# A change to a kernel

A Trainium2 kernel in raw Bass. Each change is traced through the code before it is run; then its result is given, and at the end why.

## The inputs

From the reference program:

~~~python
kernel_name = 'mk_adj_resnorm_d2_adj_r2_eb8da8'
~~~

The reference program's inputs, by name, type and shape:

~~~text
x: float32 [5120, 64]
adj: float32 [5120, 5120]
L0_gnn_W_u: float32 [64, 64]
L0_gnn_diag_u: float32 [2048]
L0_gnn_par_u: float32 [2]
L0_gnn_W_i: float32 [64, 64]
L0_gnn_diag_i: float32 [3072]
L0_gnn_par_i: float32 [2]
L0_gnn_ln_gamma: float32 [64]
L0_gnn_ln_beta: float32 [64]
L1_gnn_weight: float32 [4, 64, 64]
L1_gnn_bias: float32 [64]
~~~

## The kernel

This version passes the check below. Parts that the changes do not touch are left out, as marked.

~~~python
from contextlib import ExitStack
import concourse.bass as bass
from concourse import mybir
F32 = mybir.dt.float32
BF16 = mybir.dt.bfloat16
ALU = mybir.AluOpType
ACT = mybir.ActivationFunctionType
AX = mybir.AxisListType.X
P = 128
H = 64
PH = 2 * H
Q32 = 32
BANK = 512
PW = 256
PB = PW // P
NQ = P // Q32
EPS = 1e-5
RAW = 4
TURNED = 2
# ... lines 20 to 22 left out
DMA = 16
def resnorm_chebyshev(nc, x, adj, W_u, diag_u, par_u, W_i, diag_i, par_i, gamma, beta, weight, bias, out):
    N = adj.shape[0]
    NU = diag_u.shape[0]
    NB = N // P
    NG = N // BANK
    NJ = N // PW
    GB = BANK // P
    NS = NG // 2
# ... lines 32 to 35 left out
    with ExitStack() as ctx:
        def sb(name, shape, dt=F32):
            return ctx.enter_context(nc.sbuf_tensor(name, shape, dt))
        def sem(name):
            return ctx.enter_context(nc.semaphore(name))
# ... lines 41 to 44 left out
        at = 2 * panel_size
# ... lines 46 to 48 left out
        sums1 = shared[:, 0:N]
        sums2 = shared[:, N:2 * N]
        norm_squares = [shared[:, N + n * BANK:N + (n + 1) * BANK] for n in range(NS)]
        norm_terms = [shared[:, N + (NS + n) * BANK:N + (NS + n + 1) * BANK] for n in range(NS)]
        at = 2 * N
        r_start = shared[:, at:at + NB * H].rearrange("p (k f) -> p k f", f=H)
        at += NB * H
        p_turned = shared[0:H, at:at + BANK]
# ... lines 57 to 59 left out
        terms = sb("terms", [P, NB, 3 * H])
        xq = sb("xq", [P, NB, H])
        tile_size = GB * BANK
        raw_base = sb("raw", [P, RAW * tile_size])
        turned_base = sb("turned", [P, TURNED * tile_size])
        raw = [raw_base[:, k * tile_size:(k + 1) * tile_size] for k in range(RAW)]
        turned = [turned_base[:, k * tile_size:(k + 1) * tile_size] for k in range(TURNED)]
        more = [shared[:, at + k * tile_size:at + (k + 1) * tile_size] for k in range(MORE_RAW + MORE_TURNED)]
        raw += more[:MORE_RAW]
        turned += more[MORE_RAW:]
        ident = sb("ident", [P, P])
# ... lines 71 to 73 left out
        zeros = sb("zeros", [P, BANK], BF16)
# ... lines 75 to 77 left out
        scratch = sb("scratch", [P, 4, BANK])
        at_turned = [scratch[:, 2 + k, :] for k in range(AT)]
        squares = sb("squares", [P, BANK])
        stats = sb("stats", [P, 3, 2 * GB])
        w_pair = sb("w_pair", [P, 2, PH])
# ... lines 83 to 85 left out
        diag = sb("diag", [P, NB])
        w = sb("w", [P, 4, H])
        w_sums1 = sb("w_sums1", [P, H])
        w_sums2 = sb("w_sums2", [P, H])
        w_sums3 = sb("w_sums3", [P, H])
        w_p = sb("w_p", [H, H])
        rows = sb("rows", [P, 3, H])
        bias_column = sb("bias_column", [P, 1])
        banks = [ctx.enter_context(nc.psum_tensor(f"bank{i}", [P, BANK], F32)) for i in range(8)]
        h_bank = banks[0:NS]
        t_bank = banks[5]
        turn_bank = banks[6:8]
        sum_bank = banks[6:8]
        back_bank = banks[5]
        odd_bank = banks[4]
        pt_bank = banks[4]
        o_bank = banks[3]
# ... lines 103 to 116 left out
        seg_loaded = [[sem(f"seg_loaded{k}_{s}") for s in range(NS)] for k in range(2)]
# ... lines 118 to 129 left out
        h_turned = sem("h_turned")
        y_copied = sem("y_copied")
        normed = sem("normed")
        dve_step = sem("dve_step")
        pool_step = sem("pool_step")
        var_made = sem("var_made")
        root_made = sem("root_made")
        w_cleared = sem("w_cleared")
        raw_loaded = [sem(f"raw_loaded{k}") for k in range(RAW + MORE_RAW)]
        tile_turned = sem("tile_turned")
        tile_used = sem("tile_used")
# ... lines 141 to 146 stand in the diff
        weights_made = sem("weights_made")
        xq_step = sem("xq_step")
        pt_turned = sem("pt_turned")
        pt_copied = sem("pt_copied")
        o_summed = sem("o_summed")
        o_copied = sem("o_copied")
        out_summed = sem("out_summed")
        out_taken = sem("out_taken")
        out_made = sem("out_made")
        out_stored = [sem(f"out_stored{k}") for k in range(2)]
        SEGS = [NS - 1 - k for k in range(NS)]
        DOWN = [NG - 1 - k for k in range(NG)]
        TILED = NS - 1
# ... lines 160 to 166 stand in the diff
        END3 = [sum(g + 1 for g in ROWS3[:i + 1]) for i in range(NG)]
        PAIR = 2 * NG
        first_rows = [(g, DOWN[k + i]) for k in range(0, NG, 2) for g in range(2) for i in range(2)]
# ... lines 170 to 177 stand in the diff
                slot = n % count
                before = T2 // base if slot < base else 0
# ... lines 180 to 186 stand in the diff
            return a.rearrange("p (k o) -> p k o", o=1).to_broadcast([P, count, H])
        def quarter(a, g, q):
            return a[BANK * g + P * q:BANK * g + P * (q + 1), :].rearrange("(c j) f -> j c f", j=Q32)
        def chunk_order(a):
            return a.rearrange("p (q c j) -> p c q j", q=NQ, j=Q32)
        def split(a):
            return a.rearrange("p (c q j) -> p c q j", q=NQ, j=Q32)
        block = ctx.enter_context(nc.Block())
        @block.sync
        def _(sp):
            sp.dma_start(diag_rows[0:UB, :], diag_u.rearrange("(b p) -> b p", p=P)).then_inc(consts_loaded, DMA)
            sp.dma_start(diag_rows[UB:NB, :], diag_i.rearrange("(b p) -> b p", p=P)).then_inc(consts_loaded, DMA)
            sp.dma_start(e[:, :, :], x.rearrange("(b p) f -> p b f", p=P)).then_inc(x_loaded, DMA)
            sp.wait_ge(w_cleared, 1)
            for k, a in enumerate((W_u, W_i)):
                for half in range(2):
                    rows_of = slice(H * half, H * (half + 1))
                    sp.dma_start(w_pair[rows_of, k, rows_of], a).then_inc(consts_loaded, DMA)
            for k, a in enumerate((par_u, par_i)):
                sp.dma_start(par[:, 2 * k:2 * k + 2], a.rearrange("(o n) -> o n", o=1).to_broadcast([P, 2]))\
                    .then_inc(consts_loaded, DMA)
            seg_rows = adj.rearrange("(s b p) c -> s p b c", p=P, b=SB)
            block_rows = adj.rearrange("(b i) c -> i b c", i=Q32)
            tile_rows = adj.rearrange("(g b i) c -> g i b c", b=BANK // Q32, i=Q32)
            def load_tile(slot, last, first_block, column):
                if last is not None:
                    sp.wait_ge(tile_turned, last + 1 + RAW)
                for q in reversed(range(NQ)):
                    sp.dma_start(raw[slot][Q32 * q:Q32 * (q + 1), :].rearrange("p (b c) -> p b c", c=P),
                                 block_rows[:, bass.ds(first_block, BANK // Q32), column + P * q:column + P * (q + 1)])\
                        .then_inc(raw_loaded[slot], DMA)
            def load_layer0_tile(k, last, column):
                if last is not None:
                    sp.wait_ge(tile_turned, last + 1 + RAW)
                for q in range(NQ):
                    sp.dma_start(raw[k][Q32 * q:Q32 * (q + 1), :].rearrange("p (b c) -> p b c", c=P),
                                 tile_rows[2 * SEGS[k] + 1][:, :, bass.ds(column + P * q, P)])\
                        .then_inc(raw_loaded[k], DMA)
            def load_panel(slot, uses, column, tiles=(), first=False):
                for k, s in enumerate(SEGS):
                    if k < TILED:
                        sp.wait_ge(seg_done, (uses * 2 + slot) * TILED + (k + 1))
                    elif not first:
                        sp.wait_ge(low_made, uses * 2 + (slot - 1))
                    sp.dma_start(panels[slot][:, s * SB:(s + 1) * SB, :], seg_rows[s][:, :, bass.ds(column, PW)])\
                        .then_inc(seg_loaded[slot][s], DMA)
                    if tiles and k in (1, 3):
                        load_layer0_tile(*tiles[k // 2])
            load_panel(0, 0, 0, first=True)
            load_panel(1, 0, PW, [(0, None, 0), (1, None, 0)], first=True)
            with sp.Fori(2, NJ // 2 + 1) as pair:
                end = sp.snap(pair * BANK)
                for slot in range(2):
                    load_panel(slot, pair - 1, end + (slot - 2) * PW,
                               [((2 * slot + 2 + n) % RAW, (pair - 1) * TILED + (2 * slot - 2 + n - RAW),
                                 end + (slot - 2) * BANK) for n in range(2)])
            for n in range(2, TILED):
                load_layer0_tile(n, T1 - TILED + n - RAW, (NG - 1) * BANK)
            for n, (g, c) in enumerate(first_rows):
                load_tile(n % RAW, T1 + n - RAW, g * (BANK // Q32), c * BANK)
            with sp.Fori(1, NG // 2) as two:
                for n in range(PAIR):
                    load_tile(n % RAW, two * PAIR + (T1 + n - RAW), (two * 2 + n // NG) * (BANK // Q32), DOWN[n % NG] * BANK)
            for n, (g, c) in enumerate(late_tiles):
                slot, _, last = late_slots(n)[0:3]
                load_tile(slot, last, g * (BANK // Q32), c * BANK)
        @block.gpsimd
        def _(pool):
            nc.gpsimd.memset(ident[:, :], 0.0).then_inc(pool_step, 1)
            nc.gpsimd.memset(both[:, :], 0.0).then_inc(pool_step, 1)
            pool.wait_ge(pool_step, 2)
            nc.gpsimd.affine_select(out=ident[:, :], in_=ident[:, :], compare_op=ALU.not_equal, fill=1.0,
# ... lines 259 to 264 left out
            nc.gpsimd.memset(zeros[:, :], 0.0).then_inc(zeroed, 1)
            pool.wait_ge(t_ready, 1)
            for k, a in enumerate((gamma, beta, bias)):
                pool.dma_start(rows[:, k, :], a.rearrange("(o f) -> o f", o=1).to_broadcast([P, H]))\
                    .then_inc(late_loaded, DMA)
            for k in range(2):
                pool.dma_start(w[H * k:H * (k + 1), :, :], weight.rearrange("k i o -> i k o"))\
                    .then_inc(late_loaded, DMA)
            for g in range(NG):
                for q in range(NQ):
                    pool.dma_start(xq[Q32 * q:Q32 * (q + 1), g * GB:(g + 1) * GB, :], quarter(x, g, q))\
                        .then_inc(xq_loaded, DMA)
            nc.gpsimd.memset(terms[:, :, H:3 * H], 0.0).then_inc(zeroed, 1)
            pool.wait_ge(late_loaded, DMA * 5)
            pool.wait_ge(xq_loaded, DMA * NG * NQ)
# ... lines 280 to 284 left out
            for n, g in enumerate(ROWS3):
                pool.wait_ge(out_made, n + 1)
                for q in range(NQ):
                    pool.dma_start(quarter(out, g, q), by_chunk(scratch[Q32 * q:Q32 * (q + 1), 2 + n % 2, 0:GB * H], H))\
                        .then_inc(out_stored[n % 2], DMA)
            for k in range(2):
                pool.wait_ge(out_stored[k], DMA * NQ * (NG // 2))
        @block.vector
        def _(dve):
# ... lines 294 to 304 left out
            def variance(squares_of, count):
                var = stats[:, 0, 0:count]
                chain(nc.vector.tensor_reduce(out=var, in_=squares_of, axis=AX, op=ALU.add))
                nc.vector.tensor_scalar(var, var, 1.0 / H, EPS, ALU.mult, ALU.add).then_inc(var_made, 1)
# ... lines 309 to 314 left out
            dve.sem_inc(tile_turned, RAW)
            nc.vector.memset(w_pair[:, :, :], 0.0).then_inc(w_cleared, 1)
            dve.wait_ge(consts_loaded, DMA * 8)
# ... lines 318 to 323 left out
            dve.wait_ge(x_loaded, DMA)
            for s in SEGS:
                b = slice(s * SB, (s + 1) * SB)
                nc.vector.tensor_tensor(xq[:, b, :], e[:, b, :], wide(diag[:, b], SB), ALU.mult).then_inc(x_scaled, 1)
# ... lines 328 to 332 left out
            def turn_tile(slot, loads, place, last):
                dve.wait_ge(raw_loaded[slot], loads)
                if last is not None:
                    dve.wait_ge(tile_used, last + 1 + TURNED)
                nc.vector.transpose(turned[place].rearrange("p (c b i) -> p b c i", c=GB, i=Q32),
                                    raw[slot].rearrange("p (b c i) -> p b c i", c=GB, i=Q32))\
                    .then_inc(tile_turned, 1)
            def turn_low(slot, j, quadrants=range(NQ)):
                if 0 in quadrants:
                    dve.wait_ge(low_used, j)
                low = panels[slot][:, SEGS[-1] * SB:(SEGS[-1] + 1) * SB, :].rearrange("p b (cc c) -> p b cc c", c=P)
                for q in quadrants:
                    for c in range(NQ):
# ... lines 346 to 348 left out
                if NQ - 1 in quadrants:
                    last.then_inc(low_made, 1)
            def quarter_t(m):
                for q in range(NQ):
# ... lines 353 to 356 left out
            def center_xq(g):
                part = xq[:, bass.ds(g * GB, GB), :]
# ... lines 359 to 362 left out
                nc.vector.tensor_scalar(mean, mean, 1.0 / H, None, ALU.mult).then_inc(xq_step, 1)
                dve.wait_ge(xq_step, g * 3 + 2)
                nc.vector.tensor_tensor(part, part, wide(mean, GB), ALU.subtract).then_inc(xq_step, 1)
                dve.wait_ge(xq_step, g * 3 + 3)
            def beside_panel(slot, j, m, first, rest):
                dve.wait_ge(t_ready, j)
                if m is not None:
                    quarter_t(m)
                turn_low(slot, j)
                for n in range(2):
                    turn_tile((first + n) % RAW, rest * (DMA * NQ) + DMA * NQ * ((first + n) // RAW + 1),
                              n % TURNED, rest * TILED + (first + n - TURNED))
            beside_panel(0, 1, None, 0, 0)
            with dve.Fori(0, NG - 1 - NG // 2) as m:
                beside_panel(1, m * 2 + 2, m, 2, m)
                beside_panel(0, m * 2 + 3, None, 4, m)
            dve.wait_ge(late_loaded, DMA * 5)
            dve.wait_ge(ident_made, 2)
            chain(nc.vector.tensor_copy(centre[:, :], ident[:, :]))
            remove_mean(by_chunk(centre[:, :], H), 2)
            chain(nc.vector.tensor_tensor(by_chunk(centre_gamma[:, :], H), by_chunk(centre[:, :], H),
                                          rows[:, 0:1, :].to_broadcast([P, 2, H]), ALU.mult))
            remove_mean(by_chunk(centre_gamma[:, :], H), 2)
# ... lines 386 to 389 left out
            chain(nc.vector.tensor_tensor(squares[0:H, 0:H], rows[0:H, 2, :], both[0:H, :], ALU.mult))
            chain(nc.vector.tensor_reduce(out=bias_column[0:H, :], in_=squares[0:H, 0:H], axis=AX, op=ALU.add))
            lo, hi = slice(0, H), slice(H, P)
            nc.vector.tensor_tensor(w_p[:, :], w[lo, 0, :], w[lo, 2, :], ALU.subtract).then_inc(weights_made, 1)
            nc.vector.tensor_tensor(w_sums1[lo, :], w[lo, 1, :], w[lo, 3, :], ALU.subtract).then_inc(weights_made, 1)
            nc.vector.tensor_scalar(w_sums1[hi, :], w[hi, 2, :], 2.0, None, ALU.mult).then_inc(weights_made, 1)
            nc.vector.tensor_scalar(w_sums2[lo, :], w[lo, 2, :], 2.0, None, ALU.mult).then_inc(weights_made, 1)
            nc.vector.tensor_scalar(w_sums2[hi, :], w[hi, 3, :], 2.0, None, ALU.mult).then_inc(weights_made, 1)
            nc.vector.tensor_scalar(w_sums3[:, :], w[:, 3, :], 2.0, None, ALU.mult).then_inc(weights_made, 1)
            with dve.Fori(NG - 1 - NG // 2, NG - 1) as m:
# ... lines 400 to 405 left out
            turn_low(1, NJ, range(NQ // 2))
            for t in (T1 - 2, T1 - 1):
                turn_tile(t % RAW, DMA * NQ * (t // RAW + 1), t % TURNED, t - TURNED)
            turn_low(1, NJ, range(NQ // 2, NQ))
            def norm_step(n, step):
                y, sq = by_chunk(norm_terms[n], H), by_chunk(squares[:, :], H)
                k = slice(2 * SEGS[n] * GB, 2 * (SEGS[n] + 1) * GB)
                if step == 0:
                    dve.wait_ge(y_copied, n + 1)
                    variance(by_chunk(norm_squares[n], H), 2 * GB)
                elif step == 1:
                    chain(nc.vector.tensor_tensor(y, y, inverse_root(2 * GB), ALU.mult))
                elif step == 2:
                    chain(nc.vector.tensor_tensor(y, y, xq[:, k, :], ALU.add))
                    chain(nc.vector.tensor_tensor(sq, y, y, ALU.mult))
                elif step == 3:
# ... lines 422 to 469 stand in the diff
                if n >= 2:
                    dve.wait_ge(out_stored[n % 2], DMA * NQ * (n // 2))
                dve.wait_ge(out_summed, n + 1)
                halves = by_chunk(out_bank[n % 2][:, :], PH)
                chain(nc.vector.tensor_copy(y, halves[:, :, 0:H]))
                nc.vector.tensor_tensor(y, halves[:, :, H:PH], y, ALU.add).then_inc(out_taken, 1)
                dve.wait_ge(out_taken, n + 1)
                chain(nc.vector.tensor_tensor(sq, y, y, ALU.mult))
# ... lines 478 to 491 stand in the diff
                if t == 1:
                    write_r(ROWS2 - 1, DOWN[-1])
                if t - FINISH in END3:
                    finish(END3.index(t - FINISH))
            finish(NG - 1)
        @block.scalar
        def _(act):
            for n in range(NS):
                act.wait_ge(x_turned, n + 1)
                if n >= 2:
                    act.wait_ge(e_product, n - 1)
                nc.scalar.copy(scratch[:, n % 2, :], turn_bank[n % 2][:, :]).then_inc(x_copied, 1)
            act.sem_inc(at_copied, 2)
            def copy_turned(i, before):
                act.wait_ge(at_made, before + (i + 1))
                act.wait_ge(at_used, before + (i + 1))
                nc.scalar.copy(at_turned[i % AT], turn_bank[i % 2][:, :]).then_inc(at_copied, 1)
            def keep_t(slot, j):
                act.wait_ge(t_summed, j + 1)
                nc.scalar.copy(t_sum[:, :], t_bank[:, 0:PW]).then_inc(t_copied, 1)
                act.wait_ge(t_combined, j + 1)
                nc.scalar.copy(t_cols[:, slot, :], t_bank[:, PW:PW + PB * H]).then_inc(t_ready, 1)
# ... lines 514 to 519 left out
            with act.Fori(1, NJ // 2) as two:
                layer0_panel(0, two * 2)
                layer0_panel(1, two * 2 + 1)
            def take_h(n, s):
                if n < TILED:
                    act.wait_ge(at_used, AT + (NJ - 1) * ITEMS + (n + 1) * PB)
                    act.wait_ge(tile_used, TURNED + T1 - TILED + n + 1)
                else:
                    act.wait_ge(low_used, NJ + 1)
                nc.scalar.copy(split(scratch[:, n % 2, :]), chunk_order(h_bank[s][:, :])).then_inc(h_copied, 1)
            def take_y(n, s):
# ... lines 531 to 533 left out
                nc.scalar.copy(norm_terms[n].rearrange("p (g c f) -> p c g f", g=2, f=H),
# ... lines 535 to 538 left out
            for k, s in enumerate(SEGS):
                for cc in range(PB):
                    if k < TILED:
                        copy_turned(k * PB + cc, (NJ - 1) * ITEMS)
                    if k >= 1:
                        (take_h, take_y)[cc](k - 1, SEGS[k - 1])
                    if (k, cc) == (NS - 1, PB - 1):
                        take_h(k, SEGS[k])
                    if (k, cc) == (3, 1):
                        root(0, 2 * GB)
                        root(1, 2 * GB)
                    if k >= 4:
                        root(2 * k - 6 + cc, 2 * GB)
            take_y(NS - 1, SEGS[-1])
            for n in range(2 * NS - 6, 2 * NS):
                root(n, 2 * GB)
            def take_row(n, parity, tiles, kept):
                act.wait_ge(tile_used, TURNED + tiles)
                nc.scalar.copy(split(scratch[:, parity, :]), chunk_order(sum_bank[parity][:, :])).then_inc(row_copied, 1)
# ... lines 558 to 571 stand in the diff
                nc.scalar.copy(p_turned, pt_bank[0:H, :]).then_inc(pt_copied, 1)
                act.wait_ge(o_summed, i + 1)
                nc.scalar.activation(o_turned, o_bank[:, :], ACT.Identity, bias=bias_column[:, :]).then_inc(o_copied, 1)
            for i in range(NG):
                done = [j for j in range(i) if END3[j] + FINISH < END3[i] and not (i > 1 and END3[j] + FINISH < END3[i - 1])]
                if i >= 1:
# ... lines 578 to 584 stand in the diff
        def _(pe):
            pe.sem_inc(seg_done, 2 * TILED)
            pe.sem_inc(low_used, 1)
            pe.sem_inc(at_used, AT)
            pe.sem_inc(tile_used, TURNED)
            pe.wait_ge(ident_made, 2)
            pe.wait_ge(consts_loaded, DMA * 8)
            nc.tensor.transpose(t_bank[:, 0:NB], diag_rows[:, :], ident[0:NB, 0:NB]).then_inc(diag_turned, 1)
            def turn_x(n, s):
                pe.wait_ge(x_scaled, n + 1)
                if n >= 2:
                    pe.wait_ge(x_copied, n - 1)
                for c in range(SB // 2):
                    b = s * SB + 2 * c
                    last = nc.tensor.transpose(turn_bank[n % 2][:, c * P:(c + 1) * P],
                                               xq[:, b:b + 2, :].rearrange("p k f -> p (k f)"), ident[:, :])
                last.then_inc(x_turned, 1)
            def multiply_x(n, s):
# ... lines 603 to 605 left out
                for c in range(SB // 2):
                    items = int(s * SB + 2 * c >= UB)
                    last = nc.tensor.matmul(banks[n % 2][:, c * PH:(c + 1) * PH], scratch[:, n % 2, c * P:(c + 1) * P],
                                            w_pair[:, items, :], start=True, stop=True)
                last.then_inc(e_product, 1)
            turn_x(0, SEGS[0])
            for n, s in enumerate(SEGS):
                if n + 1 < NS:
                    turn_x(n + 1, SEGS[n + 1])
                multiply_x(n, s)
            def add_t(slot, k, half, half_count, signal=None):
                s = SEGS[k]
                last = None
                for b in range(half * SB // half_count, (half + 1) * SB // half_count):
# ... lines 620 to 623 left out
                    last = nc.tensor.matmul(t_bank[H * odd:H * (odd + 1), 0:PW], e[:, s * SB + b, :],
                                            panels[slot][:, s * SB + b, :], start=(k == 0 and b < 2),
                                            stop=(k == NS - 1 and b >= SB - 2))
                return last
            UNITS = [(k, cc) for k in range(NS) for cc in range(PB)]
            def turn_blocks(slot, k, cc, before):
                i = k * PB + cc
                pe.wait_ge(at_copied, before + (i + 1))
                for b in range(GB):
                    last = nc.tensor.transpose(turn_bank[i % 2][:, b * P:(b + 1) * P],
                                               panels[slot][:, SEGS[k] * SB + b, cc * P:(cc + 1) * P], ident[:, :])
                last.then_inc(at_made, 1)
            def add_h(slot, k, cc, before, stop):
                i = k * PB + cc
                pe.wait_ge(at_copied, before + (i + 3))
                nc.tensor.matmul(h_bank[SEGS[k]][0:H, :], t_cols[:, slot, cc * H:(cc + 1) * H], at_turned[i % AT],
                                 start=False, stop=stop, skip_group_check=True).then_inc(at_used, 1)
            def add_h_low(slot, cc, j, stop):
                if cc == 0:
                    pe.wait_ge(low_made, j)
                for gg in range(2):
                    last = nc.tensor.matmul(h_bank[SEGS[-1]][H * gg:H * (gg + 1), :],
                                            t_cols[:, slot, cc * H:(cc + 1) * H],
                                            low_turned[:, gg * GB:(gg + 1) * GB, cc, :],
                                            start=False, stop=stop, skip_group_check=True)
                if cc == PB - 1:
                    last.then_inc(low_used, 1)
            def add_h_tile(k, c, t, stop):
                if c == 0:
                    pe.wait_ge(tile_turned, t + (1 + RAW))
                last = nc.tensor.matmul(h_bank[SEGS[k]][H:P, :], t_quart[:, c * H:(c + 1) * H],
                                        turned[k % TURNED][:, c * BANK:(c + 1) * BANK],
                                        start=False, stop=stop, skip_group_check=True)
                if c == GB - 1:
                    last.then_inc(tile_used, 1)
# ... lines 659 to 664 left out
            def layer0_panel(slot, j, loads, group=None):
                before = (j - 1) * ITEMS
# ... lines 667 to 676 left out
                for u, (k, cc) in enumerate(UNITS):
                    if u < ITEMS:
                        turn_blocks(1 - slot, k, cc, before)
                    if u == 0:
                        pe.wait_ge(t_ready, j)
                    if cc == 0:
                        pe.wait_ge(seg_loaded[slot][SEGS[k]], loads)
# ... lines 684 to 690 left out
            for k in range(NS):
                pe.wait_ge(e_made, k + 1)
                pe.wait_ge(seg_loaded[0][SEGS[k]], DMA)
# ... lines 694 to 696 left out
            for s in SEGS:
                nc.tensor.matmul(h_bank[s][:, :], zeros[:, 0:P], zeros[:, :], start=True, stop=False,
                                 skip_group_check=True)
            combine_t(0)
            layer0_panel(1, 1, DMA)
            with pe.Fori(0, NJ // 2 - 1) as two:
                layer0_panel(0, two * 2 + 2, (two + 2) * DMA, two)
                layer0_panel(1, two * 2 + 3, (two + 2) * DMA, two)
            def turn_h(n, s):
                pe.wait_ge(h_copied, n + 1)
                if n >= 1:
                    pe.wait_ge(y_copied, n)
                for bank, matrix in ((h_bank[s], centre), (t_bank, centre_gamma)):
                    for c in range(GB):
                        last = nc.tensor.matmul(bank[:, c * P:(c + 1) * P], scratch[:, n % 2, c * P:(c + 1) * P],
                                                matrix[:, :], start=True, stop=True)
                last.then_inc(h_turned, 1)
            pe.wait_ge(weights_made, 6)
            pe.wait_ge(t_ready, NJ)
            before = (NJ - 1) * ITEMS
            for u in range(len(UNITS) + 1):
                if u < ITEMS:
                    turn_blocks(1, *UNITS[u], before)
                if u == 0:
                    continue
# ... lines 722 to 724 left out
                else:
                    add_h(1, k, cc, before, cc == PB - 1)
                    if u == 1:
                        pe.wait_ge(t_quartered, NG)
                    for c in range(cc * GB // PB, (cc + 1) * GB // PB):
                        add_h_tile(k, c, T1 - TILED + k, c == GB - 1)
                if cc == 0 and k >= 1:
                    turn_h(k - 1, SEGS[k - 1])
            def add_tile(t, place, c, parity, first, last_tile, columns, middle=None):
                pe.wait_ge(tile_turned, t + 1 + RAW)
                for i in range(GB):
                    if i == GB // 2 and middle:
                        middle()
                    last = nc.tensor.matmul(sum_bank[parity][:, :], terms[:, c * GB + i, columns],
                                            turned[place][:, i * BANK:(i + 1) * BANK],
                                            start=(first and i == 0), stop=(last_tile and i == GB - 1),
                                            skip_group_check=True)
                last.then_inc(tile_used, 1)
            def add_tile_halves(t, place, c, parity, first, last_tile, middle=None):
                pe.wait_ge(tile_turned, t + 1 + RAW)
                for i in range(GB):
                    if i == GB // 2 and middle:
                        middle()
                    odd = i % 2
                    last = nc.tensor.matmul(sum_bank[parity][H * odd:H * (odd + 1), :],
                                            terms[:, c * GB + i, 2 * H:3 * H],
                                            turned[place][:, i * BANK:(i + 1) * BANK],
                                            start=(first and i < 2), stop=(last_tile and i >= GB - 2))
                last.then_inc(tile_used, 1)
            def turn_row(n, parity, width):
                pe.wait_ge(row_copied, n + 1)
                for c in range(GB):
# ... lines 757 to 771 stand in the diff
                pe.wait_ge(fold_cleared, 1)
# ... lines 773 to 812 stand in the diff
                    last = nc.tensor.transpose(pt_bank[0:H, c * P:(c + 1) * P], terms[:, g * GB + c, 0:H], ident[:, :])
                last.then_inc(pt_turned, 1)
# ... lines 815 to 829 stand in the diff
                    pe.wait_ge(out_taken, i - 1)
                for c in range(GB):
                    last = nc.tensor.transpose(out_bank[i % 2][:, c * P:(c + 1) * P], o_turned[:, c * P:(c + 1) * P],
                                               ident[:, :])
                last.then_inc(out_summed, 1)
            for i, g in enumerate(ROWS3):
# ... lines 836 to 847 stand in the diff
                        turn_output(END3.index(so_far - 2))
                    if k == 0 and i > 0:
                        output(i - 1, ROWS3[i - 1])
            turn_p(NG - 1, ROWS3[-1])
            output(NG - 1, ROWS3[-1])
            turn_output(NG - 1)
_INS = ["x", "adj", "L0_gnn_W_u", "L0_gnn_diag_u", "L0_gnn_par_u", "L0_gnn_W_i", "L0_gnn_diag_i", "L0_gnn_par_i",
        "L0_gnn_ln_gamma", "L0_gnn_ln_beta", "L1_gnn_weight", "L1_gnn_bias"]
def kernel(**inputs):
    import numpy as _np
    import concourse.bacc as _bacc
# ... lines 859 to 870 left out
~~~

## The check

Each version is built for the chip and then run in the instruction-level simulator with its race detector on. The run must end, and the outputs must be finite and agree with the reference within bounds. A version can fail by a data race, a semaphore race, a deadlock, NaN or inf, wrong values, a read of memory that it has not written, or a refusal by the build. The simulator fills memory that was never written with NaN and refuses most reads of bytes that still belong to an earlier tile.

## Change 1, to the kernel above

~~~diff
--- before.py
+++ after.py
@@ -141,6 +141,10 @@
         fold_cleared = sem("fold_cleared")
         odd_copied = sem("odd_copied")
         row_copied = sem("row_copied")
+        diag_used = sem("diag_used")
+        u_copied = sem("u_copied")
+        u_back = sem("u_back")
+        u_written = sem("u_written")
         row_kept = sem("row_kept")
         row_back = sem("row_back")
         row_written = sem("row_written")
@@ -160,7 +164,7 @@
         ITEMS = TILED * PB
         T1 = TILED * NG
         assert TILED == RAW and T1 % RAW == 0 and TILED // 2 * GB <= ITEMS and ITEMS % AT == 0
-        sweep2 = [(g, c) for g in DOWN for c in [*range(NG - 1, g + 1, -1), g, *([g + 1] if g + 1 < NG else [])]]
+        sweep2 = [(g, c) for g in DOWN for c in range(NG - 1, g, -1)]
         ROWS3 = [g for k in range(NG // 2) for g in (NG - 1 - k, k)]
         sweep3 = [(g, c) for g in ROWS3 for c in range(g, -1, -1)]
         FINISH = 4
@@ -170,8 +174,11 @@
         T2 = T1 + NG * NG
         late_tiles = sweep2 + sweep3
         row_end = {n: T1 + ((n + 1) * NG if n else PAIR - 2) for n in range(NG)}
-        for n in range(NG, 3 * NG):
-            row_end[n] = row_end[n - 1] + (n - NG + 1 if n < 2 * NG else ROWS3[n - 2 * NG] + 1)
+        ROWS1, ROWS2 = NG, 2 * NG - 1
+        for n in range(ROWS1, ROWS2 + NG):
+            row_end[n] = row_end[n - 1] + (n - ROWS1 + 1 if n < ROWS2 else ROWS3[n - ROWS2] + 1)
+        def place1(g, c, n):
+            return TURNED + g % 2 if g == c else n % TURNED
         def late_slots(n):
             found = []
             for base, count in ((RAW, RAW + MORE_RAW), (TURNED, TURNED + MORE_TURNED)):
@@ -180,7 +187,6 @@
                 last = T2 + n - count if n >= count else (T2 - base + slot if slot < base else None)
                 found += [slot, before + n // count, last]
             return found
-        ROWS1, ROWS2 = NG, 2 * NG
         def by_chunk(a, width):
             return a.rearrange("p (k f) -> p k f", f=width)
         def wide(a, count):
@@ -422,48 +428,55 @@
                     variance(sq, 2 * GB)
                 else:
                     nc.vector.tensor_tensor(terms[:, k, 0:H], y, inverse_root(2 * GB), ALU.mult).then_inc(normed, 1)
-            def first_tile(n):
+            def sweep1_tile(n, g, c):
                 t = T1 + n
-                turn_tile(t % RAW, DMA * NQ * (t // RAW + 1), t % TURNED, t - TURNED)
+                if g == c and g >= 2:
+                    dve.wait_ge(diag_used, g - 1)
+                turn_tile(t % RAW, DMA * NQ * (t // RAW + 1), place1(g, c, n), t - TURNED)
             steps_left = [(n, step) for n in range(NS) for step in range(5)]
             def norm_steps(count):
                 for _ in range(count):
                     norm_step(*steps_left.pop(0))
             norm_steps(5)
-            first_tile(0)
+            sweep1_tile(0, *first_rows[0])
             norm_steps(3)
-            first_tile(1)
+            sweep1_tile(1, *first_rows[1])
             norm_steps(2)
             for n in range(2, PAIR):
-                first_tile(n)
+                sweep1_tile(n, *first_rows[n])
                 norm_steps(min(len(steps_left), 2 if n == 2 else 1))
             nc.vector.memset(squares[0:H, :], 0.0).then_inc(fold_cleared, 1)
-            def write_q(n, chunks):
-                dve.wait_ge(row_back, n + 1)
-                got = by_chunk(back_bank[:, :], PH)
-                nc.vector.tensor_copy(terms[:, chunks, H:2 * H], got[:, :, 0:H])
-                nc.vector.scalar_tensor_tensor(out=r_start[:, chunks, :], in0=got[:, :, H:PH], scalar=2.0,
-                                               in1=terms[:, chunks, 0:H], op0=ALU.mult, op1=ALU.subtract)\
+            def write_q(g):
+                dve.wait_ge(row_back, g + 1)
+                nc.vector.tensor_copy(terms[:, g * GB:(g + 1) * GB, H:2 * H], by_chunk(back_bank[:, :], PH)[:, :, 0:H])\
                     .then_inc(row_written, 1)
+            def write_u(g):
+                dve.wait_ge(u_back, g + 1)
+                k = slice(g * GB, (g + 1) * GB)
+                nc.vector.scalar_tensor_tensor(out=terms[:, k, 2 * H:3 * H] if g == NG - 1 else r_start[:, k, :],
+                                               in0=by_chunk(back_bank[:, :], PH)[:, :, H:PH], scalar=2.0,
+                                               in1=terms[:, k, 0:H], op0=ALU.mult, op1=ALU.subtract)\
+                    .then_inc(u_written, 1)
             def write_r(n, g):
                 dve.wait_ge(row_back, n + 1)
                 k = slice(g * GB, (g + 1) * GB)
                 nc.vector.scalar_tensor_tensor(out=terms[:, k, 2 * H:3 * H], in0=by_chunk(back_bank[:, 0:GB * H], H),
                                                scalar=2.0, in1=r_start[:, k, :], op0=ALU.mult, op1=ALU.add)\
                     .then_inc(row_written, 1)
-            def sweep1_tiles(two, i_from, i_to):
-                for i in range(i_from, i_to):
-                    turn_tile(i % RAW, two * (DMA * NQ * PAIR // RAW) + DMA * NQ * ((T1 + i) // RAW + 1),
-                              i % TURNED, two * PAIR + (T1 + i - TURNED))
-            write_q(0, slice(0, GB))
-            with dve.Fori(1, NG // 2) as two:
-                for r in range(2):
-                    row = two * 2 + (r - 1)
-                    sweep1_tiles(two, r * NG, r * NG + 2)
-                    write_q(row, bass.ds(row * GB, GB))
-                    sweep1_tiles(two, r * NG + 2, (r + 1) * NG)
+            write_q(0)
+            for g in range(2, NG):
+                for k, c in enumerate(DOWN):
+                    sweep1_tile(g * NG + k, g, c)
+                    if g == 2 and k == 0:
+                        write_u(0)
+                    if k == 1:
+                        write_q(g - 1)
+                    if k == 6:
+                        write_u(g - 1)
             def late_tile(n):
                 slot, uses, _, place, _, last = late_slots(n)
+                if last is None and place >= TURNED:
+                    dve.wait_ge(diag_used, NG - TURNED + 1 + place - TURNED)
                 turn_tile(slot, DMA * NQ * (uses + 1), place, last)
             def finish(n):
                 y, sq = by_chunk(scratch[:, 2 + n % 2, 0:GB * H], H), by_chunk(squares[:, 0:GB * H], H)
@@ -478,14 +491,16 @@
                 variance(sq, GB)
                 nc.vector.tensor_tensor(y, y, inverse_root(GB), ALU.mult).then_inc(out_made, 1)
             n = 0
-            for i, g in enumerate(DOWN):
-                for k in range(NG - g):
+            for i, g in enumerate(DOWN[1:]):
+                for k in range(i + 1):
                     late_tile(n)
+                    if i > 0 and k == 1:
+                        write_r(ROWS1 + i - 1, g + 1)
+                    if n == TURNED - 1:
+                        write_q(NG - 1)
+                    if n == TURNED:
+                        write_u(NG - 1)
                     n += 1
-                    if i == 0:
-                        write_q(NG - 1, slice((NG - 1) * GB, NG * GB))
-                    elif k == 1:
-                        write_r(ROWS1 + i - 1, DOWN[i - 1])
             for t in range(len(sweep3)):
                 late_tile(n)
                 n += 1
@@ -558,14 +573,29 @@
                 if kept is not None:
                     act.wait_ge(row_copied, n + 1)
                     nc.scalar.copy(kept, scratch[:, parity, :]).then_inc(row_kept, 1)
-            take_row(0, 0, row_end[0], sums1[:, 0:BANK])
-            take_row(1, 1, row_end[1], sums1[:, BANK:2 * BANK])
+            def take_q(g, parity, tiles):
+                act.wait_ge(tile_used, TURNED + tiles)
+                nc.scalar.copy(split(scratch[0:H, parity, :]), chunk_order(sum_bank[parity][0:H, :]))\
+                    .then_inc(row_copied, 1)
+                act.wait_ge(row_copied, g + 1)
+                nc.scalar.copy(sums1[0:H, bass.ds(g * BANK, BANK)], scratch[0:H, parity, :]).then_inc(row_kept, 1)
+            def take_u(g, parity):
+                act.wait_ge(diag_used, g + 1)
+                nc.scalar.copy(split(scratch[H:P, parity, :]), chunk_order(sum_bank[parity][H:P, :]))\
+                    .then_inc(u_copied, 1)
+                act.wait_ge(u_copied, g + 1)
+                nc.scalar.copy(sums1[H:P, bass.ds(g * BANK, BANK)], scratch[H:P, parity, :]).then_inc(row_kept, 1)
+            take_q(0, 0, row_end[0])
+            take_u(0, 0)
+            take_q(1, 1, row_end[1])
             with act.Fori(1, NG // 2) as two:
                 for r in range(2):
+                    take_u(two * 2 + (r - 1), 1 - r)
                     act.wait_ge(tile_used, (two * 2 + r) * (NG - 1) + (TURNED + T1 + NG))
                     nc.scalar.copy(squares[H:P, :], odd_bank[H:P, :]).then_inc(odd_copied, 1)
-                    take_row(two * 2 + r, r, (two * 2 + r + 1) * NG + T1, sums1[:, bass.ds((two * 2 + r) * BANK, BANK)])
-            for i, g in enumerate(DOWN):
+                    take_q(two * 2 + r, r, (two * 2 + r + 1) * NG + T1)
+            take_u(NG - 1, 1)
+            for i, g in enumerate(DOWN[1:]):
                 take_row(ROWS1 + i, i % 2, row_end[ROWS1 + i], sums2[:, g * BANK:(g + 1) * BANK])
             def take_output(i):
                 act.wait_ge(pt_turned, i + 1)
@@ -578,7 +608,7 @@
                     take_output(i - 1)
                 for j in done:
                     root(2 * NS + j, GB)
-                take_row(ROWS2 + i, i % 2, row_end[ROWS2 + i], None)
+                take_row(ROWS2 + i, (ROWS2 + i) % 2, row_end[ROWS2 + i], None)
             take_output(NG - 1)
             root(2 * NS + NG - 1, GB)
         @block.tensor
@@ -757,15 +787,30 @@
                     last = nc.tensor.transpose(back_bank[:, c * width:(c + 1) * width],
                                                scratch[0:width, parity, c * P:(c + 1) * P], ident[0:width, 0:width])
                 last.then_inc(row_back, 1)
-            def add_tile_p(t, place, c, parity, first, middle=None):
+            def add_diag(g, i):
+                last = nc.tensor.matmul(sum_bank[g % 2][H:P, :], terms[:, g * GB + i, H:2 * H],
+                                        turned[place1(g, g, 0)][:, i * BANK:(i + 1) * BANK], start=False,
+                                        stop=(i == GB - 1), skip_group_check=True)
+                if i == GB - 1:
+                    last.then_inc(diag_used, 1)
+            def turn_u(g):
+                pe.wait_ge(u_copied, g + 1)
+                for c in range(GB):
+                    last = nc.tensor.transpose(back_bank[:, c * P:(c + 1) * P], scratch[:, g % 2, c * P:(c + 1) * P],
+                                               ident[:, :])
+                last.then_inc(u_back, 1)
+            def add_tile_p(t, place, c, parity, first, middle=None, diag=None):
                 pe.wait_ge(tile_turned, t + 1 + RAW)
                 for i in range(GB):
                     if i == GB // 2 and middle:
                         middle()
-                    out_part = (sum_bank[parity][0:H, :], odd_bank[H:P, :])[i % 2]
-                    last = nc.tensor.matmul(out_part, terms[:, c * GB + i, 0:H],
+                    apart = i % 2 and diag is None
+                    last = nc.tensor.matmul(odd_bank[H:P, :] if apart else sum_bank[parity][0:H, :],
+                                            terms[:, c * GB + i, 0:H],
                                             turned[place][:, i * BANK:(i + 1) * BANK], start=(first and i == 1),
                                             stop=False, skip_group_check=True)
+                    if diag is not None:
+                        add_diag(diag, i)
                 last.then_inc(tile_used, 1)
             def fold(row, parity):
                 pe.wait_ge(odd_copied, row - 1)
@@ -773,40 +818,62 @@
                 nc.tensor.matmul(sum_bank[parity][0:H, :], both[:, :], squares[:, :], start=False, stop=False,
                                  skip_group_check=True)
             def sweep1_row(row, parity, tile):
+                pe.wait_ge(u_copied, row - 1)
+                nc.tensor.matmul(sum_bank[parity][:, :], zeros[:, 0:P], zeros[:, :], start=True, stop=False,
+                                 skip_group_check=True)
                 for k, c in enumerate(DOWN):
+                    place = place1(row, c, k)
+                    middle = None
                     if k == 0:
-                        nc.tensor.matmul(sum_bank[parity][:, :], zeros[:, 0:P], zeros[:, :], start=True, stop=False,
-                                         skip_group_check=True)
-                        add_tile_p(tile, 0, c, parity, True, lambda: turn_row(row - 1, 1 - parity, PH))
-                        continue
+                        middle = lambda: turn_q(row - 1)
+                    elif k == 4:
+                        middle = lambda: turn_u(row - 1)
+                    if k == 2:
+                        pe.wait_ge(row_written, row)
+                        if c < row:
+                            for i in range(GB):
+                                add_diag(row - 1, i)
                     if c >= row:
-                        add_tile_p(tile + k, k % TURNED, c, parity, False)
+                        add_tile_p(tile + k, place, c, parity, k == 0, middle, row - 1 if k == 2 else None)
                         continue
                     if c == row - 1:
                         pe.wait_ge(row_written, row)
-                    add_tile(tile + k, k % TURNED, c, parity, False, k == NG - 1, slice(0, PH),
-                             (lambda: fold(row, parity)) if c == row - 2 else None)
+                    if c == row - 2 and k == 4:
+                        middle = lambda: (turn_u(row - 1), fold(row, parity))
+                    elif c == row - 2:
+                        middle = lambda: fold(row, parity)
+                    add_tile(tile + k, place, c, parity, False, k == NG - 1, slice(0, PH), middle)
+            def turn_q(g):
+                if g >= 1:
+                    pe.wait_ge(u_written, g)
+                turn_row(g, g % 2, PH)
             pe.wait_ge(zeroed, 2)
             for n, (g, c) in enumerate(first_rows):
                 if n % 4 == 0:
                     pe.wait_ge(normed, n // 4 + 1)
                 if n == PAIR - 1:
                     pe.wait_ge(row_written, 1)
-                middle = {0: lambda: turn_h(NS - 1, SEGS[-1]), PAIR - 2: lambda: turn_row(0, 0, PH)}.get(n)
-                add_tile(T1 + n, n % TURNED, c, g, n in (0, 2), n in (PAIR - 3, PAIR - 1), slice(0, PH), middle)
+                    for i in range(GB):
+                        add_diag(0, i)
+                middle = {0: lambda: turn_h(NS - 1, SEGS[-1]), PAIR - 2: lambda: turn_q(0),
+                          PAIR - 1: lambda: turn_u(0)}.get(n)
+                add_tile(T1 + n, place1(g, c, n), c, g, n in (0, 2), n in (PAIR - 3, PAIR - 1), slice(0, PH), middle)
             for g in range(2, NG):
                 sweep1_row(g, g % 2, T1 + g * NG)
+            turn_q(NG - 1)
+            pe.wait_ge(row_written, NG)
+            for i in range(GB):
+                add_diag(NG - 1, i)
+            turn_u(NG - 1)
             t = T2
-            for i, g in enumerate(DOWN):
-                mine = [c for row, c in sweep2 if row == g]
-                before = ROWS1 + i - 1
-                if i == 0:
-                    turn_row(before, 1, PH)
-                for k, c in enumerate(mine):
-                    if k == len(mine) - 1:
-                        pe.wait_ge(row_written, before + 1)
-                    middle = (lambda: turn_row(before, 1 - i % 2, H)) if k == 0 and i > 0 else None
-                    add_tile(t, late_slots(t - T2)[3], c, i % 2, k == 0, k == len(mine) - 1, slice(H, 3 * H), middle)
+            for i, g in enumerate(DOWN[1:]):
+                for k, c in enumerate(range(NG - 1, g, -1)):
+                    if i == 0:
+                        pe.wait_ge(u_written, NG)
+                    elif c == g + 1:
+                        pe.wait_ge(row_written, ROWS1 + i)
+                    middle = (lambda: turn_row(ROWS1 + i - 1, 1 - i % 2, H)) if k == 0 and i > 0 else None
+                    add_tile(t, late_slots(t - T2)[3], c, i % 2, k == 0, c == g + 1, slice(H, 3 * H), middle)
                     t += 1
             def turn_p(i, g):
                 for c in range(GB):
@@ -815,15 +882,17 @@
             def output(i, g):
                 at = slice(g * BANK, (g + 1) * BANK)
                 pe.wait_ge(row_copied, ROWS2 + i + 1)
-                pe.wait_ge(row_kept, ROWS2)
+                pe.wait_ge(row_kept, 2 * NG + NG - 1)
                 pe.wait_ge(weights_made, 6)
                 if i:
                     pe.wait_ge(o_copied, i)
                 nc.tensor.matmul(o_bank[0:H, :], w_sums1[:, :], sums1[:, at], start=True, stop=False)
-                nc.tensor.matmul(o_bank[H:PH, :], w_sums2[:, :], sums2[:, at], start=True, stop=False)
-                nc.tensor.matmul(o_bank[0:H, :], w_sums3[:, :], scratch[:, i % 2, :], start=False, stop=True)
+                if g < NG - 1:
+                    nc.tensor.matmul(o_bank[H:PH, :], w_sums2[:, :], sums2[:, at], start=True, stop=False)
+                nc.tensor.matmul(o_bank[0:H, :], w_sums3[:, :], scratch[:, (ROWS2 + i) % 2, :], start=False, stop=True)
                 pe.wait_ge(pt_copied, i + 1)
-                nc.tensor.matmul(o_bank[H:PH, :], w_p[:, :], p_turned, start=False, stop=True).then_inc(o_summed, 1)
+                nc.tensor.matmul(o_bank[H:PH, :], w_p[:, :], p_turned, start=(g == NG - 1), stop=True)\
+                    .then_inc(o_summed, 1)
             def turn_output(i):
                 pe.wait_ge(o_copied, i + 1)
                 if i >= 2:
@@ -836,12 +905,12 @@
                 for k in range(g + 1):
                     middle = None
                     if k == 0 and i == 0:
-                        middle = lambda: turn_row(ROWS2 - 1, 1, H)
+                        middle = lambda: turn_row(ROWS2 - 1, (ROWS2 - 1) % 2, H)
                     elif k == 0:
                         middle = lambda: turn_p(i - 1, ROWS3[i - 1])
                     if i == 0 and k == g:
                         pe.wait_ge(row_written, ROWS2)
-                    add_tile_halves(t, late_slots(t - T2)[3], g - k, i % 2, k == 0, k == g, middle)
+                    add_tile_halves(t, late_slots(t - T2)[3], g - k, (ROWS2 + i) % 2, k == 0, k == g, middle)
                     t += 1
                     so_far = t - T2 - len(sweep2)
                     if so_far - 2 in END3:
~~~

### Trace

1. The hunks in order.
 - Semaphores `diag_used`, `u_copied`, `u_back` and `u_written` are added.
 - `sweep2` loses its diagonal and below-diagonal tiles. `ROWS2` becomes `2 * NG - 1`, `row_end` follows, and `place1` sends diagonal tiles to `turned[2 + g % 2]`.
 - DVE: `sweep1_tile`, `write_q`, `write_u`, an unrolled sweep 1, a new wait in `late_tile`, and a new late loop.
 - ACT: `take_q` and `take_u` replace `take_row` in sweep 1. Halves of `scratch`, `sums1` and `sum_bank` are touched, with `row_kept` counted per half.
 - PE: `add_diag`, `turn_u` and `turn_q` are added, with new middles in `sweep1_row`, a tail after sweep 1 and a shorter sweep 2. `output` gets new parities and a new `row_kept` count.

2. Constants. `assert TILED == RAW` gives NS = 5, and the pairing of rows gives NG = 10. So T1 = 40, T2 = 140, PAIR = 20, `ROWS1` = 10 and `ROWS2` = 19. `sweep2` has 0+1+...+9 = 45 tiles and `sweep3` has 55. `row_end[10]` = 141 and `row_end[18]` = 185, which match.

3. Do DVE and PE agree on places? For first rows both call `place1(g, c, n)`. Later DVE passes `g*NG+k` and PE passes `k`; NG is even, so the remainders agree. `turned[2]` is first written at n = 17, the tile (0,0). There DVE has waited for `tile_used` of t = 55, and PE completes matmuls in program order (the Trainium skill, TensorE page), so earlier PE reads of panels in `shared` are over. MORE_TURNED is in left-out lines, so whether `turned[3]` exists cannot be read here.

4. Is a diagonal place reused too soon? For row g, DVE waits `diag_used >= g - 1`, which is `add_diag(g-2)`. PE does that in row g-1 at k = 2, after `row_written >= g-1`; DVE's `write_q(g-2)` comes after tile k = 1 of row g-1. This closes on the wait and makes no cycle.

5. First rows. Tile n = 17 ends row 0. `take_q(0,0,58)` waits `tile_used >= 60`, exactly after t = 57. PE's middle of n = 18 is `turn_q(0)`, which raises `row_back` to 1. DVE turns n = 18 and 19, then `write_q(0)` raises `row_written` to 1. PE at n = 19 passes that wait, runs `add_diag(0, i)` and raises `diag_used` to 1. ACT's `take_u(0,0)` raises `u_copied`, and the middle `turn_u(0)` raises `u_back` to 1. DVE's `write_u(0)` follows the first tile of row 2. PE's `turn_q(1)` in row 2 at k = 0 waits `u_written >= 1`, which is met.

6. Does `back_bank` get overwritten while DVE reads it? `turn_u(g)` follows PE's wait `row_written >= g+1`, and `turn_q(g)` waits `u_written >= g`. Both reads are closed off.

7. Middle trip, row 7: k = 2 has c = 7, so `add_diag(6)` is interleaved with the p matmuls. It goes to `sum_bank[0][H:P]`, the p half to `sum_bank[1][0:H]`. At k = 4, c = 5 = row - 2, the middle runs `turn_u(6)` then `fold`. ACT's order is `take_u(6)`, then the odd copy at `tile_used >= 52 + 63 = 115`, which is t = 112, k = 2. The order agrees.

8. Row 9: k = 1 has c = 8 and waits `row_written >= 9`. `write_q(8)` comes after DVE's k = 1 tile and needs `turn_q(8)`, the middle of k = 0. `add_diag(8)` precedes the k = 2 tile whose middle is `fold(9)`, so ACT's `take_u(8)` can finish first. The odd copy needs `tile_used >= 133`, which is t = 130. No cycle. After row 9, `row_back` = 9 and `u_written` = 9, since `write_u(8)` is at DVE's k = 6.

9. ACT scratch halves: `take_u(g)` waits for `diag_used >= g+1`, later on PE than `turn_u(g-2)`, which read that parity. `take_q(g)` waits for the end of row g. `row_kept` totals 10 + 10 + 9 = 29, equal to `2 * NG + NG - 1`. Closed.

10. The tail on PE. `turn_q(9)` raises `row_back` to 10. `pe.wait_ge(row_written, NG)` needs `write_q(9)`. Then `add_diag(9)` and `turn_u(9)` raise `diag_used` and `u_back` to 10. Sweep 2 begins with i = 0, g = 8, c = 9 at `if i == 0: pe.wait_ge(u_written, NG)`, so `u_written` must reach 10 before the first sweep-2 tile. The middle at i = 0 is None; `turn_row(ROWS1 + 0, ...)` first appears at i = 1, k = 0.

11. DVE's late loop by hand, with `for i, g in enumerate(DOWN[1:])` and `for k in range(i + 1)`:
 - i = 0, g = 8, k = 0, n = 0: `late_tile(0)`, nothing else.
 - i = 1, g = 7, k = 0, n = 1: `late_tile(1)`, then `n == TURNED - 1` runs `write_q(9)`, and `row_written` becomes 10.
 - i = 1, k = 1, n = 2: `late_tile(2)`. Then the first test, `if i > 0 and k == 1`, is true, so `write_r(10, 8)` runs before the test `if n == TURNED: write_u(NG - 1)`.

12. Can that `write_r(10, 8)` proceed? It begins `dve.wait_ge(row_back, n + 1)`, that is `row_back >= 11`. Increments of `row_back` come only from `turn_row`: ten from `turn_q(0..9)`. `turn_u` raises `u_back`, so it does not help. The eleventh is `turn_row(10)`, in PE's i = 1, k = 0, after PE's i = 0 tile.

13. PE's i = 0 tile waits `u_written >= 10`. The only incrementer is `write_u`, run for 0..8 so far; the tenth is `write_u(9)`, which stands after `write_r(10, 8)` in DVE's stream. Thus DVE waits for PE's `row_back` 11 and PE waits for DVE's `u_written` 10. DVE is in order, and a blocking wait holds what follows. ACT cannot break this: `take_row(10)` waits for a tile PE has not used. The cycle stands on every schedule.

14. Remaining places. `late_tile(2)` waits `diag_used >= 9` if its place is 2, and place 3 waits for 10; a place of 4 would wait for 11, never reached, but that count is left out. In `output`, g = 9 skips `sums2`, and `w_p` starts the H:PH half. The parity `(ROWS2 + i) % 2` agrees between ACT and PE.

15. Weighing. The sweep-1 handoffs close on their waits, and no earlier race was found. The certain fault is the order of `write_r(10, 8)` before `write_u(9)` in one trip of the late loop, against PE's `pe.wait_ge(u_written, NG)`. The forecast is that DVE and PE wait on each other for ever at the start of sweep 2.

Verdict before the run: it deadlocks (chance of passing: 3 in 100).

### Result

The version deadlocked.

~~~text
DeadlockException: Deadlock detected!
simulate(): machine quiescent with 19 timeline(s) still parked — deadlock:
  core 0 I-1430: parked on SemWait { wait: SyncWait { sync_type: semaphore, id: 170, ant_name: Some("out_made"), wait_mode: sem_ge_imm, wait_value: Some(1), wait_reg: None }, receive_overhead_ns: 8 }
  core 0 I-2314: parked on SemWait { wait: SyncWait { sync_type: semaphore, id: 160, ant_name: Some("row_back"), wait_mode: sem_ge_imm, wait_value: Some(11), wait_reg: None }, receive_overhead_ns: 7 }
  core 0 I-3094: parked on SemWait { wait: SyncWait { sync_type: semaphore, id: 151, ant_name: Some("tile_used"), wait_mode: sem_ge_imm, wait_value: Some(143), wait_reg: None }, receive_overhead_ns: 8 }
[cut]
~~~

## Trying a fix

Steps 11 to 13 found this fault. The printed park on `row_back` 11 is `write_r(10, 8)`, standing ahead of `write_u(9)`. The park on `tile_used` 143 is ACT's `take_row(10)`: `TURNED` 2 plus `row_end[10]` 141. The message is cut, so PE's wait on `u_written` is not shown.

~~~diff
--- before.py
+++ after.py
@@ -495,10 +495,10 @@
                 for k in range(i + 1):
                     late_tile(n)
-                    if i > 0 and k == 1:
-                        write_r(ROWS1 + i - 1, g + 1)
                     if n == TURNED - 1:
                         write_q(NG - 1)
                     if n == TURNED:
                         write_u(NG - 1)
+                    if i > 0 and k == 1:
+                        write_r(ROWS1 + i - 1, g + 1)
                     n += 1
             for t in range(len(sweep3)):
~~~

At n = 2 `write_u(9)` now waits only for `u_back` 10, which PE raises before sweep 2. `u_written` 10 releases tile 140, `take_row(10)` and `turn_row(10)`, and then `write_r(10, 8)`. Later rows and the totals `row_written` 19 and `row_kept` 29 agree. Sweeps 2 and 3 are only now reached, so a hidden fault is possible; a turned place 4 would wait for `diag_used` 11. The left-out tile count likely stops at place 3. Chance of passing: 80 in 100.

The patched version passed the check.

The run confirms the order of the late loop and that no second fault was hidden from the check; the patched version was not run on a chip. The patch cures the fault: all the change's work stays, and only the order within the n = 2 trip differs. "likely stops at place 3" guessed at a left-out count. The pass bears it out, since a place of 4 would have waited for a `diag_used` of 11 that nothing supplies.

## Why change 1 failed

The rule is from the code: an engine's stream stops at a wait, so an increment behind it cannot release what that wait needs. In the kernel before the change, `write_q(NG - 1, ...)` ran at i == 0, ahead of any `write_r`, and it wrote its part of `terms` and of `r_start` under one wait and one signal.

A chip would likely hang too (not run): the waits are semaphores, and the Trainium skill's hang page names unsatisfiable waits as a cause.

The trace in hindsight. The forecast was right, by the true cause. Steps 11 to 13 decided it.

Step 1 is false in "loses its diagonal and below-diagonal tiles": the old row g held columns 9 down to g, so only the 10 diagonal tiles go, 55 to 45. Step 4 is false for g = 2 in "PE does that in row g-1 at k = 2": `add_diag(0)` runs at n = 19, in the first-rows loop.

Steps 3 and 14 left `turned[3]` and a place of 4 open, as MORE_TURNED is left out. The parked I-2314 shows that `late_tile(2)` got through, and the patched version passes with the same `diag_used` waits and with `place1` sending odd diagonal tiles to `turned[3]`, so that place exists.

To carry over. When a change adds a new producer step to an in-order engine's loop, run its trips by hand, above all one where two conditions hold at once, and check that no wait stands ahead of the increment another engine needs before it can satisfy that wait.
